# A change to a kernel

A Trainium2 kernel in raw Bass. Each change is traced through the code before it is run; then its result is given, and at the end why.

## The inputs

The reference program's inputs, by name, type and shape:

~~~text
x: float32 [128, 128, 256]
adj: bool [128, 128, 128]
L0_gnn_Wq: float32 [256, 256]
L0_gnn_Wk: float32 [256, 256]
L0_gnn_Wv: float32 [256, 256]
L0_gnn_Wo: float32 [256, 256]
L0_gnn_bo: float32 [256]
L1_gnn_Wq: float32 [256, 256]
L1_gnn_Wk: float32 [256, 256]
L1_gnn_Wv: float32 [256, 256]
L1_gnn_Wo: float32 [256, 256]
L1_gnn_bo: float32 [256]
L2_gnn_Wq: float32 [256, 256]
L2_gnn_Wk: float32 [256, 256]
L2_gnn_Wv: float32 [256, 256]
L2_gnn_Wo: float32 [256, 256]
L2_gnn_bo: float32 [256]
L3_gnn_map_w: float32 [256, 256]
L3_gnn_map_b: float32 [256]
L3_gnn_q_w: float32 [256, 256]
L3_gnn_q_b: float32 [256]
L3_gnn_k_w: float32 [256, 256]
L3_gnn_k_b: float32 [256]
L3_gnn_gcn_map_w: float32 [256, 256]
L3_gnn_gcn_map_b: float32 [256]
L3_gnn_gcn_W: float32 [32, 32]
~~~

## The kernel

This version passes the check below. Parts that the changes do not touch are left out, as marked.

~~~python
from contextlib import ExitStack
import concourse.bass as bass
from concourse import mybir
F32 = mybir.dt.float32
F32R = mybir.dt.float32r
BF16 = mybir.dt.bfloat16
U8 = mybir.dt.uint8
I32 = mybir.dt.int32
ALU = mybir.AluOpType
ACT = mybir.ActivationFunctionType
AX_X = mybir.AxisListType.X
P = 128
STREAMS = 2
GB = 2
MASKED = 2.0 ** 100
LN_EPS = 1e-5
HI, LO = 0, 1
SPLIT_PRODUCTS = [(HI, HI), (HI, LO), (LO, HI)]
def build(nc, x, adj, attn_w, attn_bo, gcn_w, gcn_cols, gcn_tail, out):
    B, N, D = x.shape
    LAYERS = attn_w.shape[0]
    H, DH = 4, 64
    GH, DK = 8, 32
    DC = D // P
    NT = B // (GB * STREAMS)
    GF = GB * D
    THRESHOLD = 0.1
    GSCALE = float(DK) ** -0.5
    NORM2_MIN = 1e-16
    assert N == P and DC == 2 and H * DH == D and GH * DK == D
    WQ, WK, WV, WO = range(4)
    WM, WMQ, WMK, WG = range(4)
    RAW_MT, RAW_M, RAW_QT, RAW_KT = range(4)
    with ExitStack() as ctx:
        def sb(name, shape, dt=F32):
            return ctx.enter_context(nc.sbuf_tensor(name, shape, dt))
        def sem(name):
            return ctx.enter_context(nc.semaphore(name))
        def sems(name):
            return [sem(f"{name}{s}") for s in range(STREAMS)]
# ... lines 41 to 44 left out
        ident = sb("ident", [P, P])
        ident_bf = sb("ident_bf", [P, P], BF16)
# ... lines 47 to 52 left out
        def per_stream(name, shape, dt=F32):
            return [sb(f"{name}{s}", shape, dt) for s in range(STREAMS)]
        stage = per_stream("stage", [P, GB, D])
# ... lines 56 to 58 left out
        xt = [[sb(f"xt_hi{s}", [P, DC, GB * N], F32R), sb(f"xt_lo{s}", [P, DC, GB * N], F32R)]
              for s in range(STREAMS)]
        ot = [[sb(f"ot_hi{s}", [P, DC, GB * N], F32R), sb(f"ot_lo{s}", [P, DC, GB * N], F32R)]
              for s in range(STREAMS)]
        qt = per_stream("qt", [P, DC, GB * N])
        kt = per_stream("kt", [P, DC, GB * N])
        v_rows = per_stream("v_rows", [P, GF])
        probs_all = sb("probs_all", [P, STREAMS, GB * H * N])
        probs_t_all = sb("probs_t_all", [P, STREAMS, 2, GB * H * N])
# ... lines 68 to 70 left out
        mask_raw = [mask_words[s][:].bitcast(U8) for s in range(STREAMS)]
        mask_add = per_stream("mask_add", [P, GB, N], BF16)
        neg_max = per_stream("neg_max", [P, 8])
        row_sum = per_stream("row_sum", [P, GB, GH])
# ... lines 75 to 80 left out
        mean_var = per_stream("mean_var", [P, GB, 2])
        log_var = per_stream("log_var", [P, GB])
        rstd = per_stream("rstd", [P, GB])
        RG = 2
        probs = [probs_all[:, s].rearrange("p (b h j) -> p b h j", b=GB, h=H) for s in range(STREAMS)]
        gates_t = [[probs_t_all[:, s, half].rearrange("p (b h i) -> p b h i", b=GB, h=H) for half in range(2)]
                   for s in range(STREAMS)]
        probs_t = [gates_t[s][0] for s in range(STREAMS)]
        flat = {name: [v[s][:].rearrange("p c n -> p (c n)") for s in range(STREAMS)]
                for name, v in (("m", m_rows), ("sq", square), ("q", qt), ("k", kt))}
        psum = [ctx.enter_context(nc.psum_tensor(f"psum{s}", [P, 4, 512], F32)) for s in range(STREAMS)]
        SC0, SC1, WK0, WK1 = range(4)
        x_mid = nc.dram_tensor("x_mid", [B, N, D], F32, kind="Internal").ap()
        FREED, FULL = 1, 2
        loaded = sems("loaded")
        mask_loaded = sems("mask_loaded")
        kept = sems("kept")
        stored = sems("stored")
        const_ready = sem("const_ready")
        ones_ready = sem("ones_ready")
        raw_loaded = sem("raw_loaded")
        bias_loaded = sem("bias_loaded")
        w_hi_ready = sem("w_hi_ready")
        w_split = sem("w_split")
        wo_split = sem("wo_split")
        mask_ready = sems("mask_ready")
        x_keep_ready = sems("x_keep_ready")
        xt_psum = sems("xt_psum")
        xt_hi_ready, xt_lo_ready = sems("xt_hi_ready"), sems("xt_lo_ready")
        q_psum, k_psum, v_psum = sems("q_psum"), sems("k_psum"), sems("v_psum")
        v_ready = sems("v_ready")
        scores_psum = sems("scores_psum")
        q_ready, k_ready = sems("q_ready"), sems("k_ready")
        max_ready = [sems(f"max{b}_ready") for b in range(GB)]
        exp_ready = [sems(f"exp{b}_ready") for b in range(GB)]
        rcp_ready = [sems(f"rcp{b}_ready") for b in range(GB)]
        probs_ready = [sems(f"probs{b}_ready") for b in range(GB)]
        pt_psum = [sems(f"pt{b}_psum") for b in range(GB)]
        pt_ready = [sems(f"pt{b}_ready") for b in range(GB)]
        o_psum = sems("o_psum")
        ot_hi_ready, ot_lo_ready = sems("ot_hi_ready"), sems("ot_lo_ready")
        wo_psum = sems("wo_psum")
        y_ready = sems("y_ready")
        bn_ready, mv_ready = sems("bn_ready"), sems("mv_ready")
        log_ready, rstd_ready = sems("log_ready"), sems("rstd_ready")
        x_done = sems("x_done")
        graph_raw_loaded = sem("graph_raw_loaded")
        gb_wide_ready = sem("gb_wide_ready")
        fused_psum, fused_hi_ready, fused_ready = sem("fused_psum"), sem("fused_hi_ready"), sem("fused_ready")
# ... lines 130 to 142 left out
        ATTN_ITS = LAYERS * NT
        block = ctx.enter_context(nc.Block())
        def graphs(t, s):
            return bass.ds(t * (STREAMS * GB) + s * GB, GB)
        def credit(eng, *families):
            for family in families:
                for one in family:
                    eng.sem_inc(one, 1)
        @block.sync
        def _(sp):
            for s in range(STREAMS):
                sp.sem_inc(stored[s], 16)
            def load(t, it, s, source):
                sp.wait_ge(xt_psum[s], it + FREED)
                sp.wait_ge(x_keep_ready[s], it + FREED)
                if source is x_mid:
                    sp.wait_ge(stored[s], (it - NT) * 16 + 32)
                sp.dma_start(stage[s][:], source[graphs(t, s), :, :].rearrange("b n d -> n b d")) \
                  .then_inc(loaded[s], 16)
                sp.wait_ge(mask_ready[s], it + FREED)
                sp.dma_start(mask_words[s][:], adj[graphs(t, s), :, :].rearrange("b i j -> i b j")) \
                  .then_inc(mask_loaded[s], 16)
            def store(t, it, s, target):
                sp.wait_ge(x_done[s], it + FULL)
                sp.wait_ge(stored[s], it * 16 + 16)
                sp.dma_start(target[graphs(t, s), :, :].rearrange("b n d -> n b d"),
                             x_new[s][:].rearrange("p (b d) -> p b d", b=GB)).then_inc(stored[s], 16)
            def load_raw(layer):
                if not isinstance(layer, int) or layer > 0:
                    sp.wait_ge(wo_split, layer)
                sp.dma_start(raw_w[:], attn_w[bass.ds(layer, 1)].rearrange("l m (c p) o -> p (l m) c o", p=P)) \
                  .then_inc(raw_loaded, 16)
            def load_bias(layer):
                for s in range(STREAMS):
                    sp.wait_ge(x_keep_ready[s], layer * NT + FREED)
                sp.dma_start(bias_rows[:], attn_bo[bass.ds(layer, 1)].rearrange("l p o -> p (l o)")) \
                  .then_inc(bias_loaded, 16)
            def store_both(layer, t):
                for s in range(STREAMS):
                    store(t, layer * NT + t, s, x_mid)
# ... lines 183 to 198 left out
            def load_graph_weights():
                sp.wait_ge(wo_split, LAYERS)
                sp.dma_start(raw_w[:], gcn_w[0:4].rearrange("m (c p) o -> p m c o", p=P)).then_inc(graph_raw_loaded, 16)
                sp.dma_start(raw_g[:], gcn_w[4].rearrange("(c p) o -> p c o", p=P)).then_inc(graph_raw_loaded, 16)
                sp.dma_start(cols[:], gcn_cols).then_inc(graph_raw_loaded, 16)
                sp.wait_ge(const_ready, 9)
                for r in range(P // DK):
                    sp.dma_start(tail_w[r * DK:(r + 1) * DK, r * DK:(r + 1) * DK], gcn_tail) \
                      .then_inc(graph_raw_loaded, 16)
# ... lines 208 to 212 left out
            def graph_load(t, s):
                sp.wait_ge(xt_psum[s], ATTN_ITS + t + FREED)
                sp.wait_ge(x_keep_ready[s], ATTN_ITS + FREED)
                sp.wait_ge(stored[s], (ATTN_ITS - NT + t) * 16 + 32)
                sp.dma_start(stage[s][:], x_mid[graphs(t, s), :, :].rearrange("b n d -> n b d")).then_inc(loaded[s], 16)
                sp.wait_ge(keep_ready[s], t + FREED)
                sp.wait_ge(mask_ready[s], ATTN_ITS + t + FREED)
                sp.dma_start(mask_words[s][:], adj[graphs(t, s), :, :].rearrange("b i j -> i b j")) \
                  .then_inc(mask_loaded[s], 16)
            def load_keep(t, s):
                sp.wait_ge(y_ready[s], ATTN_ITS + t + FREED)
                sp.dma_start(x_keep[s][:].rearrange("p (b d) -> p b d", b=GB),
                             x_mid[graphs(t, s), :, :].rearrange("b n d -> n b d")).then_inc(kept[s], 16)
# ... lines 226 to 245 left out
        def _(pool):
            credit(pool, mask_ready, x_keep_ready, keep_ready, x_done)
            pool.memset(ident[:], 0.0).then_inc(const_ready, 1)
            pool.wait_ge(const_ready, 1)
            pool.affine_select(out=ident[:], in_=ident[:], compare_op=ALU.not_equal, fill=1.0, base=0,
                               pattern=[[-1, P]], channel_multiplier=1).then_inc(const_ready, 1)
            pool.wait_ge(const_ready, 2)
            pool.tensor_copy(ident_bf[:], ident[:]).then_inc(const_ready, 1)
            pool.memset(tail_w[:], 0.0).then_inc(const_ready, 1)
            pool.memset(head_ones[:], 0.0).then_inc(const_ready, 1)
            pool.wait_ge(const_ready, 5)
            for r in range(P // DK):
                pool.memset(head_ones[r * DK:(r + 1) * DK, r * DK:(r + 1) * DK], 1.0).then_inc(const_ready, 1)
                pool.wait_ge(const_ready, 6 + r)
            def mask_term(it, s):
                landed, freed = it * 16 + 16, it + FREED
                pool.compute_val(landed)
                pool.compute_val(freed)
                pool.wait_ge(const_ready, 9)
                pool.wait_ge(mask_loaded[s], landed)
                pool.wait_ge(scores_psum[s], freed)
                pool.tensor_scalar(mask_add[s][:], mask_raw[s], -1.0, MASKED, ALU.add, ALU.mult) \
                    .then_inc(mask_ready[s], 1)
            def add_bias(it, s, layer):
                pool.wait_ge(bias_loaded, layer * 16 + 16)
                pool.wait_ge(loaded[s], it * 16 + 16)
                pool.wait_ge(y_ready[s], it + FREED)
                pool.tensor_tensor(x_keep[s][:].rearrange("p (b f) -> p b f", b=GB), stage[s][:],
                                   bias_rows[:].unsqueeze(1).to_broadcast([P, GB, D]), ALU.add) \
                    .then_inc(x_keep_ready[s], 1)
            def norm_rows(it, s):
                full, unstored = it + FULL, it * 16 + 16
                pool.compute_val(full)
                pool.compute_val(unstored)
                pool.wait_ge(const_ready, 9)
                pool.wait_ge(rstd_ready[s], full)
                pool.wait_ge(stored[s], unstored)
                for b in range(GB):
                    last = pool.tensor_scalar(x_new[s][:, b * D:(b + 1) * D], y_sum[s][:, b * D:(b + 1) * D],
                                              mean_var[s][:, b, 0:1], rstd[s][:, b:b + 1], ALU.subtract, ALU.mult)
                last.then_inc(x_done[s], 1)
            def attention(before, now, nxt, next_layer):
                for s, other, summed in ((0, 1, before), (1, 0, now)):
                    if nxt is not None:
                        mask_term(nxt, s)
                    if summed is not None:
                        norm_rows(summed, other)
                    if nxt is not None:
                        add_bias(nxt, s, next_layer)
# ... lines 295 to 307 left out
            def graph_masks(t, s):
                landed, summed, added = t * 16 + (ATTN_ITS * 16 + 16), t + (ATTN_ITS + FREED), t * 2 + FREED
                for count in (landed, summed, added):
                    pool.compute_val(count)
                pool.wait_ge(const_ready, 9)
                pool.wait_ge(mask_loaded[s], landed)
                pool.wait_ge(y_ready[s], summed)
# ... lines 315 to 320 left out
            def graph(now, nxt):
                for s in range(STREAMS):
                    if nxt is not None:
                        graph_masks(nxt, s)
                    if now is not None:
                        norm_rows(ATTN_ITS + now, s)
# ... lines 327 to 331 left out
        def _(pe):
            credit(pe, xt_psum, v_psum, scores_psum, *pt_psum, o_psum, wo_psum, g_pair_psum, *gt_psum)
            credit(pe, q_psum, k_psum, m_psum, ss_psum, g_out_psum, out_rows_psum)
            def split_product(dst, left, right):
                n = len(SPLIT_PRODUCTS) * DC
                for i, (a, b) in enumerate(SPLIT_PRODUCTS):
                    for c in range(DC):
                        k = i * DC + c
                        last = pe.matmul(dst, left[a](c), right[b](c), start=(k == 0), stop=(k == n - 1))
                return last
            def transpose_rows(s, bank, rows):
                for b in range(GB):
                    for c in range(DC):
                        o = c * GB * N + b * N
                        last = pe.transpose(psum[s][:, bank, o:o + N], rows[:, b, c * P:(c + 1) * P], ident[:])
                return last
            def project_t(s, bank, slot):
                for m in range(DC):
                    last = split_product(
                        psum[s][:, bank, m * GB * N:(m + 1) * GB * N],
                        [lambda c, w=w: w[:, slot, c, m * P:(m + 1) * P] for w in w_part],
                        [lambda c, v=v: v[:, c, :] for v in xt[s]])
                return last
            def project_rows(s, bank, left, slot):
                for b in range(GB):
                    last = split_product(
                        psum[s][:, bank, b * D:(b + 1) * D],
                        [lambda c, v=v: v[:, c, b * N:(b + 1) * N] for v in left],
                        [lambda c, w=w: w[:, slot, c, :] for w in w_part])
                return last
            def transpose_x(it, s):
                pe.wait_ge(loaded[s], it * 16 + 16)
                transpose_rows(s, SC1, stage[s]).then_inc(xt_psum[s], 1)
            def project_qk(it, s, layer):
                pe.wait_ge(w_split, layer + 1)
                pe.wait_ge(xt_hi_ready[s], it + FULL)
                pe.wait_ge(xt_lo_ready[s], it + FULL)
                project_t(s, WK1, WQ).then_inc(q_psum[s], 1)
                project_t(s, WK0, WK).then_inc(k_psum[s], 1)
            def project_v(it, s):
                pe.wait_ge(ot_hi_ready[s], it + FREED)
                pe.wait_ge(ot_lo_ready[s], it + FREED)
                project_rows(s, SC0, xt[s], WV).then_inc(v_psum[s], 1)
            def scores(it, s):
                pe.wait_ge(mask_ready[s], it + FULL)
                pe.wait_ge(q_ready[s], it + FULL)
                pe.wait_ge(k_ready[s], it + FULL)
                pe.wait_ge(v_ready[s], it + FULL)
                pe.wait_ge(y_ready[s], it + FREED)
                for r in range(RG):
                    pe.matmul(psum[s][:, SC0 + r, :].rearrange("p (c b j) -> p c b j", c=DC, b=GB), ident_bf[:],
                              mask_add[s][:].unsqueeze(1).to_broadcast([P, DC, GB, N]), start=True, stop=True)
                for c in range(DC):
                    for b in range(GB):
                        o = (c * GB + b) * N
                        for r in range(RG):
                            rows = slice(r * DH, (r + 1) * DH)
                            last = pe.matmul(psum[s][:, SC0 + r, o:o + N], qt[s][rows, c, b * N:(b + 1) * N],
                                             kt[s][rows, c, b * N:(b + 1) * N],
                                             start=False, stop=True, skip_group_check=True)
                last.then_inc(scores_psum[s], 1)
            def transpose_probs(it, s):
                for b in range(GB):
                    pe.wait_ge(probs_ready[b][s], it + FULL)
                    for h in range(H):
                        last = pe.transpose(psum[s][:, WK0 + b, h * N:(h + 1) * N], probs[s][:, b, h, :], ident[:])
                    last.then_inc(pt_psum[b][s], 1)
            def weighted_values(it, s):
                for r in range(RG):
                    pe.wait_ge(pt_ready[r][s], it + FULL)
                for c in range(DC):
                    for b in range(GB):
                        o = (c * GB + b) * N
                        for r in range(RG):
                            v = b * D + (c * RG + r) * DH
                            last = pe.matmul(psum[s][r * DH:(r + 1) * DH, SC0, o:o + N], v_rows[s][:, v:v + DH],
                                             probs_t[s][:, r, c * GB + b, :], start=True, stop=True)
                last.then_inc(o_psum[s], 1)
            def project_out(it, s, layer):
                pe.wait_ge(wo_split, layer + 1)
                pe.wait_ge(ot_hi_ready[s], it + FULL)
                pe.wait_ge(ot_lo_ready[s], it + FULL)
                project_rows(s, SC1, ot[s], WO).then_inc(wo_psum[s], 1)
            def attention(now, nxt, layer, next_layer):
                for s, other, ending in ((0, 1, now), (1, 0, nxt)):
                    if nxt is not None:
                        transpose_x(nxt, s)
                    if ending is not None:
                        scores(ending, other)
                    if now is not None:
                        weighted_values(now, s)
                    if nxt is not None:
                        project_qk(nxt, s, next_layer)
                    if now is not None:
                        project_out(now, s, layer)
                    if nxt is not None:
                        project_v(nxt, s)
                    if ending is not None:
                        transpose_probs(ending, other)
            def fuse_weights():
                bank = psum[0]
                pe.wait_ge(graph_raw_loaded, 16 * 7)
                pe.wait_ge(gb_wide_ready, 1)
                for i in range(2):
                    for m in range(DC):
                        for c in range(DC):
                            pe.matmul(bank[:, i, m * D:(m + 1) * D], raw_w[:, RAW_M, c, m * P:(m + 1) * P],
                                      raw_w[:, RAW_QT + i, c, :], start=(c == 0), stop=(c == DC - 1))
                for m in range(DC):
                    for c in range(DC):
                        o = m * D + c * P
                        pe.matmul(bank[:, 2, o:o + P], raw_g[:, c, m * P:(m + 1) * P], tail_w[:], start=True, stop=True)
                for i in range(2):
                    for m in range(DC):
                        for c in range(DC):
                            pe.matmul(bank[:, 3, i * DC + m:i * DC + m + 1], raw_w[:, RAW_QT + i, c, m * P:(m + 1) * P],
                                      cols[:, 0, c:c + 1], start=(c == 0), stop=(c == DC - 1))
                for c in range(DC):
                    last = pe.matmul(bank[:, 3, P + c * P:P + (c + 1) * P], gb_wide[:, c, :], tail_w[:],
                                     start=True, stop=True)
                last.then_inc(fused_psum, 1)
            def graph_transpose_x(t, s):
                pe.wait_ge(loaded[s], (ATTN_ITS + t) * 16 + 16)
                transpose_rows(s, 3, stage[s]).then_inc(xt_psum[s], 1)
            def graph_project_m(t, s):
                pe.wait_ge(xt_hi_ready[s], ATTN_ITS + t + FULL)
                pe.wait_ge(xt_lo_ready[s], ATTN_ITS + t + FULL)
                project_t(s, 3, WM).then_inc(m_psum[s], 1)
            def graph_project_q(t, s):
                project_t(s, 0, WMQ).then_inc(q_psum[s], 1)
            def graph_project_k(t, s):
                project_t(s, 1, WMK).then_inc(k_psum[s], 1)
            def square_sums(t, s):
                pe.wait_ge(scaled_ready[s], t + FREED)
                pe.wait_ge(sq_ready[s], t + FULL)
                for c in range(DC):
                    last = pe.matmul(psum[s][:, 2, c * GB * N:(c + 1) * GB * N], head_ones[:], square[s][:, c, :],
                                     start=True, stop=True)
                last.then_inc(ss_psum[s], 1)
            def graph_values(t, s):
                pe.wait_ge(m_ready[s], t + FULL)
                project_rows(s, 3, xt[s], WG).then_inc(v_psum[s], 1)
            def graph_pairs(t, s, half):
                if half == 0:
                    pe.wait_ge(mask_ready[s], ATTN_ITS + t + FULL)
                    pe.wait_ge(q_ready[s], ATTN_ITS + t + FULL)
                    pe.wait_ge(k_ready[s], ATTN_ITS + t + FULL)
                    pe.wait_ge(n_ready[s], t + FULL)
                    pe.wait_ge(v_ready[s], ATTN_ITS + t + FULL)
                else:
                    for p in range(2):
# ... lines 483 to 492 left out
                last.then_inc(g_pair_psum[s], 1)
            def transpose_gates(t, s, half, p):
                pe.wait_ge(gate_ready[p][s], t * 2 + half + FULL)
                for i in range(4):
                    last = pe.transpose(psum[s][:, p, i * N:(i + 1) * N], probs[s][:, p, i, :], ident[:])
                last.then_inc(gt_psum[p][s], 1)
            def gated_values(t, s):
                for p in range(2):
                    pe.wait_ge(gt_ready[p][s], t * 2 + 1 + FULL)
                for half in range(2):
                    for b in range(GB):
                        for r in range(4):
                            p, q = divmod(r, 2)
                            v = b * D + (4 * half + r) * DK
                            o = (half * GB + b) * N
                            last = pe.matmul(psum[s][r * DK:(r + 1) * DK, 2, o:o + N], v_rows[s][:, v:v + DK],
                                             gates_t[s][half][:, p, q * GB + b, :], start=True, stop=True)
                last.then_inc(g_out_psum[s], 1)
            def transpose_out(t, s):
                pe.wait_ge(out_t_ready[s], t + FULL)
                for b in range(GB):
                    for c in range(DC):
                        o = b * D + c * P
                        last = pe.transpose(psum[s][:, 2, o:o + P], out_t[s][:, c, b * N:(b + 1) * N], ident[:])
                last.then_inc(out_rows_psum[s], 1)
            def graph(now, nxt):
                for s, other, ending in ((0, 1, now), (1, 0, nxt)):
# ... lines 520 to 543 left out
                    if nxt is not None:
                        graph_project_q(nxt, s)
                        graph_values(nxt, s)
            pe.wait_ge(const_ready, 9)
            attention(None, 0, 0, 0)
            attention(0, 1, 0, 0)
            with pe.Fori(0, LAYERS - 1) as layer:
                first, after = layer * NT, layer * NT + NT
                with pe.Fori(1, NT - 1) as t:
                    attention(first + t, first + t + 1, layer, layer)
                attention(after - 1, after, layer, layer + 1)
                attention(after, after + 1, layer + 1, layer + 1)
            first = (LAYERS - 1) * NT
            with pe.Fori(1, NT - 1) as t:
                attention(first + t, first + t + 1, LAYERS - 1, LAYERS - 1)
            attention(ATTN_ITS - 1, None, LAYERS - 1, None)
            for s in range(STREAMS):
# ... lines 561 to 564 left out
            with pe.Fori(0, NT - 1) as t:
                graph(t, t + 1)
            graph(NT - 1, None)
        @block.scalar
        def _(act):
            credit(act, xt_hi_ready, v_ready, *exp_ready, pt_ready[1], ot_hi_ready, log_ready, rstd_ready,
                   m_ready, sq_ready, ss_log_ready, inv_norm_ready, out_t_ready, q_ready, gt_ready[1])
            def split_hi(it, s, bank):
                act.wait_ge(xt_psum[s], it + FULL)
                act.wait_ge(v_psum[s], it + FREED)
                act.activation(xt[s][HI][:].rearrange("p c n -> p (c n)"), psum[s][:, bank, :], ACT.Copy) \
                   .then_inc(xt_hi_ready[s], 1)
            def q_out(it, s):
                act.wait_ge(q_psum[s], it + FULL)
                act.wait_ge(scores_psum[s], it + FREED)
                act.activation(flat["q"][s], psum[s][:, WK1, :], ACT.Copy, scale=float(DH) ** -0.5) \
                   .then_inc(q_ready[s], 1)
            def v_out(it, s):
                act.wait_ge(v_psum[s], it + FULL)
                act.wait_ge(o_psum[s], it + FREED)
                act.activation(v_rows[s][:], psum[s][:, SC0, :], ACT.Copy).then_inc(v_ready[s], 1)
            def exps(it, s, b):
                act.wait_ge(max_ready[b][s], it + FULL)
                act.wait_ge(pt_psum[b][s], it + FREED)
                for h in range(H):
                    last = act.activation(probs[s][:, b, h, :], psum[s][:, SC0 + b, h * N:(h + 1) * N], ACT.Exp,
                                          bias=neg_max[s][:, b * H + h:b * H + h + 1],
                                          accum_out=row_sum[s][:, b, h:h + 1])
                last.then_inc(exp_ready[b][s], 1)
            def pt1(it, s):
                act.wait_ge(pt_psum[1][s], it + FULL)
                act.activation(probs_t[s][:, 1].rearrange("p h i -> p (h i)"), psum[s][:, WK1, :], ACT.Copy) \
                   .then_inc(pt_ready[1][s], 1)
            def ot_hi(it, s):
                act.wait_ge(o_psum[s], it + FULL)
                act.wait_ge(wo_psum[s], it + FREED)
                act.activation(ot[s][HI][:].rearrange("p c n -> p (c n)"), psum[s][:, SC0, :], ACT.Copy) \
                   .then_inc(ot_hi_ready[s], 1)
            def rstd_of(it, s):
                act.wait_ge(mv_ready[s], it + FULL)
                act.activation(log_var[s][:], mean_var[s][:, :, 1], ACT.Ln, bias=eps_col[:, 0:1]) \
                   .then_inc(log_ready[s], 1)
                act.wait_ge(log_ready[s], it + FULL)
                act.activation(rstd[s][:], log_var[s][:], ACT.Exp, scale=-0.5).then_inc(rstd_ready[s], 1)
            def attention(before, now, nxt):
                for s, other, ending, summed in ((0, 1, now, before), (1, 0, nxt, now)):
                    if now is not None:
                        pt1(now, s)
                    if nxt is not None:
                        split_hi(nxt, s, SC1)
                    if ending is not None:
                        exps(ending, other, 0)
                    if now is not None:
                        ot_hi(now, s)
                    if ending is not None:
                        exps(ending, other, 1)
                    if nxt is not None:
                        q_out(nxt, s)
                    if summed is not None:
                        rstd_of(summed, other)
                    if nxt is not None:
                        v_out(nxt, s)
            def m_out(t, s):
                act.wait_ge(m_psum[s], t + FULL)
                act.wait_ge(g_pair_psum[s], t * 2 + FREED)
                for c in range(DC):
                    last = act.activation(m_rows[s][:, c, :], psum[s][:, 3, c * GB * N:(c + 1) * GB * N], ACT.Identity,
                                          bias=cols[:, 0, c:c + 1])
                last.then_inc(m_ready[s], 1)
            def m_square(t, s):
                act.wait_ge(m_ready[s], t + FULL)
                act.wait_ge(n_ready[s], t + FREED)
                act.activation(flat["sq"][s], flat["m"][s], ACT.Square).then_inc(sq_ready[s], 1)
            def graph_q(t, s):
                act.wait_ge(q_psum[s], ATTN_ITS + t + FULL)
                act.wait_ge(g_pair_psum[s], t * 2 + FREED)
                for c in range(DC):
                    last = act.activation(qt[s][:, c, :], psum[s][:, 0, c * GB * N:(c + 1) * GB * N], ACT.Identity,
                                          bias=fused_b[:, 0, c:c + 1])
                last.then_inc(q_ready[s], 1)
            def graph_k(t, s):
                act.wait_ge(k_psum[s], ATTN_ITS + t + FULL)
                act.wait_ge(g_pair_psum[s], t * 2 + FREED)
                for c in range(DC):
                    last = act.activation(kt[s][:, c, :], psum[s][:, 1, c * GB * N:(c + 1) * GB * N], ACT.Identity,
                                          bias=fused_b[:, 1, c:c + 1])
                last.then_inc(k_ready[s], 1)
            def inverse_norms(t, s):
                act.wait_ge(ss_ready[s], t + FULL)
                act.activation(flat["sq"][s], flat["sq"][s], ACT.Ln).then_inc(ss_log_ready[s], 1)
                act.wait_ge(ss_log_ready[s], t + FULL)
                act.activation(flat["sq"][s], flat["sq"][s], ACT.Exp, scale=-0.5).then_inc(inv_norm_ready[s], 1)
            def graph_exps(t, s, half, p):
                act.wait_ge(max_ready[p][s], ATTN_ITS + t * 2 + half + FULL)
                if half == 0:
                    act.wait_ge(y_ready[s], ATTN_ITS + t + FREED)
                else:
                    act.wait_ge(gt_psum[p][s], t * 2 + half + FREED)
                for q in range(2):
                    for b in range(GB):
# ... lines 665 to 668 left out
                    last.then_inc(exp_ready[p][s], 1)
            def gt1(t, s, half):
                act.wait_ge(gt_psum[1][s], t * 2 + half + FULL)
                act.activation(gates_t[s][half][:, 1].rearrange("p r i -> p (r i)"), psum[s][:, 1, :], ACT.Copy) \
                   .then_inc(gt_ready[1][s], 1)
            def out_copy(t, s):
                act.wait_ge(g_out_psum[s], t + FULL)
                act.wait_ge(out_rows_psum[s], t + FREED)
                act.activation(out_t[s][:].rearrange("p c n -> p (c n)"), psum[s][:, 2, :], ACT.Copy) \
                   .then_inc(out_t_ready[s], 1)
# ... lines 679 to 709 left out
            with act.Fori(0, LAYERS - 1) as layer:
                first, after = layer * NT, layer * NT + NT
                with act.Fori(1, NT - 1) as t:
                    attention(first + t - 1, first + t, first + t + 1)
                attention(after - 2, after - 1, after)
                attention(after - 1, after, after + 1)
            first = (LAYERS - 1) * NT
            with act.Fori(1, NT - 1) as t:
                attention(first + t - 1, first + t, first + t + 1)
            attention(ATTN_ITS - 2, ATTN_ITS - 1, None)
            rstd_of(ATTN_ITS - 1, 1)
            act.wait_ge(graph_raw_loaded, 16 * 7)
            graph(None, 0)
            with act.Fori(0, NT - 1) as t:
                graph(t, t + 1)
            graph(NT - 1, None)
        @block.vector
        def _(dve):
            credit(dve, xt_lo_ready, *max_ready, *rcp_ready, *probs_ready, pt_ready[0], ot_lo_ready, y_ready, bn_ready,
                   mv_ready, ss_ready, n_ready, k_ready, *gate_ready, gt_ready[0], scale_step, scaled_ready)
            def split_lo(it, s, bank):
                dve.wait_ge(xt_hi_ready[s], it + FULL)
                dve.tensor_tensor(xt[s][LO][:].rearrange("p c n -> p (c n)"), psum[s][:, bank, :],
                                  xt[s][HI][:].rearrange("p c n -> p (c n)").bitcast(F32), ALU.subtract) \
                   .then_inc(xt_lo_ready[s], 1)
            def k_out(it, s):
                dve.wait_ge(k_psum[s], it + FULL)
                dve.wait_ge(scores_psum[s], it + FREED)
                dve.tensor_copy(flat["k"][s], psum[s][:, WK0, :]).then_inc(k_ready[s], 1)
            def maxima(it, s, b):
                dve.wait_ge(scores_psum[s], it + FULL)
                dve.wait_ge(exp_ready[b][s], it + FREED)
                dve.tensor_reduce(neg_max[s][:, b * H:(b + 1) * H],
                                  psum[s][:, SC0 + b, :].rearrange("p (h j) -> p h j", h=H),
                                  AX_X, ALU.max, negate=True).then_inc(max_ready[b][s], 1)
            def normalise(it, s, b):
                r = rcp[s][:, b * H:(b + 1) * H]
                dve.wait_ge(exp_ready[b][s], it + FULL)
                dve.reciprocal(r, row_sum[s][:, b, 0:H]).then_inc(rcp_ready[b][s], 1)
                dve.wait_ge(rcp_ready[b][s], it + FULL)
                dve.tensor_tensor(probs[s][:, b], probs[s][:, b], r.unsqueeze(2).to_broadcast([P, H, N]), ALU.mult) \
                   .then_inc(probs_ready[b][s], 1)
            def pt0(it, s):
                dve.wait_ge(pt_psum[0][s], it + FULL)
                dve.tensor_copy(probs_t[s][:, 0].rearrange("p h i -> p (h i)"), psum[s][:, WK0, :]) \
                   .then_inc(pt_ready[0][s], 1)
            def ot_lo(it, s):
                dve.wait_ge(ot_hi_ready[s], it + FULL)
                dve.tensor_tensor(ot[s][LO][:].rearrange("p c n -> p (c n)"), psum[s][:, SC0, :],
                                  ot[s][HI][:].rearrange("p c n -> p (c n)").bitcast(F32), ALU.subtract) \
                   .then_inc(ot_lo_ready[s], 1)
            def residual(it, s):
                dve.wait_ge(wo_psum[s], it + FULL)
                dve.wait_ge(x_keep_ready[s], it + FULL)
                dve.wait_ge(x_done[s], it + FREED)
                dve.tensor_tensor(y_sum[s][:], psum[s][:, SC1, :], x_keep[s][:], ALU.add).then_inc(y_ready[s], 1)
            def statistics(it, s):
                dve.wait_ge(y_ready[s], it + FULL)
                for b in range(GB):
                    last = dve.bn_stats(bn[s][:, b, :], y_sum[s][:, b * D:(b + 1) * D])
                last.then_inc(bn_ready[s], 1)
                dve.wait_ge(ones_ready, 1)
                dve.wait_ge(bn_ready[s], it + FULL)
                for b in range(GB):
                    last = dve.bn_aggr(mean_var[s][:, b, :], bn[s][:, b, :])
                last.then_inc(mv_ready[s], 1)
            def attention(before, now, nxt):
                for s, other, ending, summed in ((0, 1, now, before), (1, 0, nxt, now)):
                    if now is not None:
                        pt0(now, s)
                    if nxt is not None:
                        split_lo(nxt, s, SC1)
                    if ending is not None:
                        maxima(ending, other, 0)
                        maxima(ending, other, 1)
                    if summed is not None:
                        statistics(summed, other)
                    if ending is not None:
                        normalise(ending, other, 0)
                    if now is not None:
                        ot_lo(now, s)
                    if ending is not None:
                        normalise(ending, other, 1)
                    if nxt is not None:
# ... lines 794 to 796 left out
            def split_weights(slots, count, done):
                hi = w_part[HI][:, slots].rearrange("p m c o -> p (m c o)")
                lo = w_part[LO][:, slots].rearrange("p m c o -> p (m c o)")
                raw = raw_w[:, slots].rearrange("p m c o -> p (m c o)")
                dve.tensor_copy(hi, raw).then_inc(w_hi_ready, 1)
                dve.wait_ge(w_hi_ready, count)
                dve.tensor_tensor(lo, raw, hi.bitcast(F32), ALU.subtract).then_inc(done, 1)
            def split_qkv(layer):
                dve.wait_ge(raw_loaded, layer * 16 + 16)
                for s in range(STREAMS):
                    dve.wait_ge(v_psum[s], layer * NT + FREED)
                split_weights(slice(WQ, WO), layer * 2 + 1, w_split)
            def split_out(layer):
                for s in range(STREAMS):
                    dve.wait_ge(wo_psum[s], layer * NT + FREED)
                split_weights(slice(WO, WO + 1), layer * 2 + 2, wo_split)
            def split_fused():
# ... lines 814 to 817 left out
                dve.tensor_scalar(flat_w[HI][:, WMQ, :], bank[:, 0, :], GSCALE, None, ALU.mult)
                dve.tensor_copy(flat_w[HI][:, WMK:WG + 1, :], bank[:, 1:3, :]).then_inc(fused_hi_ready, 1)
                for c in range(DC):
                    dve.tensor_scalar(fused_b[:, 0, c:c + 1], bank[:, 3, c:c + 1], cols[:, 1, c:c + 1], GSCALE,
# ... lines 822 to 829 left out
                dve.tensor_tensor(flat_w[LO][:, WMK:WG + 1, :], bank[:, 1:3, :],
                                  flat_w[HI][:, WMK:WG + 1, :].bitcast(F32), ALU.subtract).then_inc(fused_ready, 1)
                dve.wait_ge(fused_ready, 1)
            def norm_guard(t, s):
                dve.wait_ge(ss_psum[s], t + FULL)
                dve.tensor_scalar(flat["sq"][s], psum[s][:, 2, :], NORM2_MIN, None, ALU.max).then_inc(ss_ready[s], 1)
            def normalised(t, s):
                dve.wait_ge(inv_norm_ready[s], t + FULL)
                dve.tensor_tensor(flat["m"][s], flat["m"][s], flat["sq"][s], ALU.mult).then_inc(n_ready[s], 1)
            def graph_v(t, s):
                dve.wait_ge(v_psum[s], ATTN_ITS + t + FULL)
                dve.wait_ge(g_out_psum[s], t + FREED)
                dve.tensor_tensor(v_rows[s][:].rearrange("p (b f) -> p b f", b=GB),
                                  psum[s][:, 3, :].rearrange("p (b f) -> p b f", b=GB),
                                  bias_rows[:].unsqueeze(1).to_broadcast([P, GB, D]), ALU.add).then_inc(v_ready[s], 1)
            def graph_maxima(t, s, half, p):
                dve.wait_ge(g_pair_psum[s], t * 2 + half + FULL)
                dve.wait_ge(exp_ready[p][s], ATTN_ITS + (t * 2 + half) * 2 + FREED)
                dve.tensor_reduce(neg_max[s][:, p * 4:(p + 1) * 4].rearrange("p (q b) -> p q b", q=2),
                                  psum[s][:, 2 * p:2 * p + 2, 0:GB * N].rearrange("p q (b j) -> p q b j", b=GB),
                                  AX_X, ALU.max, negate=True).then_inc(max_ready[p][s], 1)
            def gate(t, s, half, p):
                for q in range(2):
                    dve.wait_ge(exp_ready[p][s], ATTN_ITS + (t * 2 + half) * 2 + q + FULL)
                    for b in range(GB):
                        i, h, o = q * GB + b, 4 * half + 2 * p + q, (GB + b) * N
                        last = dve.scalar_tensor_tensor(probs[s][:, p, i, :], psum[s][:, 2 * p + q, o:o + N], THRESHOLD,
                                                        probs[s][:, p, i, :], ALU.is_gt, ALU.mult,
                                                        accum_out=gate_sum[s][:, b, h:h + 1])
                last.then_inc(gate_ready[p][s], 1)
            def gt0(t, s, half):
                dve.wait_ge(gt_psum[0][s], t * 2 + half + FULL)
                dve.tensor_copy(gates_t[s][half][:, 0].rearrange("p r i -> p (r i)"), psum[s][:, 0, :]) \
                   .then_inc(gt_ready[0][s], 1)
            def output_scale(t, s):
                for b in range(GB):
                    dve.wait_ge(gate_ready[b][s], t * 2 + 1 + FULL)
                dve.tensor_tensor(total[s][:], gate_sum[s][:].rearrange("p b h -> p (b h)"),
                                  row_sum[s][:].rearrange("p b h -> p (b h)"), ALU.add).then_inc(scale_step[s], 1)
                dve.wait_ge(scale_step[s], t * 3 + FULL)
                dve.reciprocal(rcp[s][:], total[s][:]).then_inc(scale_step[s], 1)
                dve.wait_ge(scale_step[s], t * 3 + 1 + FULL)
                dve.wait_ge(keep_ready[s], t + FULL)
                dve.tensor_tensor(total[s][:].rearrange("p (b h) -> p b h", b=GB),
                                  rcp[s][:].rearrange("p (b h) -> p b h", b=GB),
                                  keep[s][:].to_broadcast([P, GB, GH]), ALU.mult).then_inc(scale_step[s], 1)
            def output_rows(t, s):
                scaled = probs_all[:, s, 0:GF]
                dve.wait_ge(scale_step[s], t * 3 + 2 + FULL)
                dve.wait_ge(out_rows_psum[s], t + FULL)
                dve.tensor_tensor(scaled.rearrange("p (h d) -> p h d", d=DK),
                                  psum[s][:, 2, :].rearrange("p (h d) -> p h d", d=DK),
                                  total[s][:].unsqueeze(2).to_broadcast([P, GB * GH, DK]), ALU.mult) \
                   .then_inc(scaled_ready[s], 1)
            def output_sum(t, s):
                scaled = probs_all[:, s, 0:GF]
                dve.wait_ge(scaled_ready[s], t + FULL)
                dve.wait_ge(kept[s], t * 16 + 16)
                dve.wait_ge(x_done[s], ATTN_ITS + t + FREED)
                dve.scalar_tensor_tensor(y_sum[s][:], scaled, 0.0, x_keep[s][:], ALU.max, ALU.add) \
                   .then_inc(y_ready[s], 1)
# ... lines 891 to 955 left out
def kernel(x, adj, **w):
# ... lines 957 to 959 left out
    def arr(name):
        return np.asarray(w[name])
    x = np.ascontiguousarray(np.asarray(x))
    D = x.shape[2]
    P = 128
# ... lines 965 to 977 left out
    args = [nc.dram_tensor(f"in_{n}", a.shape, mybir.dt.from_np(a.dtype), kind="ExternalInput").ap()
            for n, a in arrays.items()]
    out = nc.dram_tensor("out", x.shape, F32, kind="ExternalOutput").ap()
# ... lines 981 to 984 left out
~~~

## The check

Each version is built for the chip and then run in the instruction-level simulator with its race detector on. The run must end, and the outputs must be finite and agree with the reference within bounds. A version can fail by a data race, a semaphore race, a deadlock, NaN or inf, wrong values, a read of memory that it has not written, or a refusal by the build. The simulator fills memory that was never written with NaN and refuses most reads of bytes that still belong to an earlier tile.

## Change 1, to the kernel above

~~~diff
--- before.py
+++ after.py
@@ -90,6 +90,9 @@
                 for name, v in (("m", m_rows), ("sq", square), ("q", qt), ("k", kt))}
         psum = [ctx.enter_context(nc.psum_tensor(f"psum{s}", [P, 4, 512], F32)) for s in range(STREAMS)]
         SC0, SC1, WK0, WK1 = range(4)
+        HP = P // 2
+        def halves(flat_ap):
+            return flat_ap.rearrange("p (g a i) -> p a g i", a=2, i=HP)
         x_mid = nc.dram_tensor("x_mid", [B, N, D], F32, kind="Internal").ap()
         FREED, FULL = 1, 2
         loaded = sems("loaded")
@@ -359,28 +362,40 @@
                         [lambda c, v=v: v[:, c, b * N:(b + 1) * N] for v in left],
                         [lambda c, w=w: w[:, slot, c, :] for w in w_part])
                 return last
+            def transpose_half(s, bank, o, rows, a):
+                half = slice(a * HP, (a + 1) * HP)
+                return pe.transpose(psum[s][:, bank + a, o * HP:(o + 1) * HP], rows[half], ident[half, half])
             def transpose_x(it, s):
                 pe.wait_ge(loaded[s], it * 16 + 16)
-                transpose_rows(s, SC1, stage[s]).then_inc(xt_psum[s], 1)
+                pe.wait_ge(const_ready, 9)
+                for b in range(GB):
+                    for c in range(DC):
+                        for a in range(2):
+                            last = transpose_half(s, SC0, c * GB + b, stage[s][:, b, c * P:(c + 1) * P], a)
+                last.then_inc(xt_psum[s], 1)
             def project_qk(it, s, layer):
                 pe.wait_ge(w_split, layer + 1)
                 pe.wait_ge(xt_hi_ready[s], it + FULL)
                 pe.wait_ge(xt_lo_ready[s], it + FULL)
                 project_t(s, WK1, WQ).then_inc(q_psum[s], 1)
-                project_t(s, WK0, WK).then_inc(k_psum[s], 1)
+                project_t(s, SC0, WK).then_inc(k_psum[s], 1)
             def project_v(it, s):
                 pe.wait_ge(ot_hi_ready[s], it + FREED)
                 pe.wait_ge(ot_lo_ready[s], it + FREED)
-                project_rows(s, SC0, xt[s], WV).then_inc(v_psum[s], 1)
+                project_rows(s, WK0, xt[s], WV).then_inc(v_psum[s], 1)
             def scores(it, s):
                 pe.wait_ge(mask_ready[s], it + FULL)
                 pe.wait_ge(q_ready[s], it + FULL)
                 pe.wait_ge(k_ready[s], it + FULL)
                 pe.wait_ge(v_ready[s], it + FULL)
                 pe.wait_ge(y_ready[s], it + FREED)
-                for r in range(RG):
-                    pe.matmul(psum[s][:, SC0 + r, :].rearrange("p (c b j) -> p c b j", c=DC, b=GB), ident_bf[:],
-                              mask_add[s][:].unsqueeze(1).to_broadcast([P, DC, GB, N]), start=True, stop=True)
+                for first in range(2):
+                    for r in range(RG):
+                        a = r if first == 0 else 1 - r
+                        half = slice(a * HP, (a + 1) * HP)
+                        pe.matmul(psum[s][:, SC0 + r, :].rearrange("p (c b j) -> p c b j", c=DC, b=GB), ident_bf[half, :],
+                                  mask_add[s][half].unsqueeze(1).to_broadcast([HP, DC, GB, N]),
+                                  start=(first == 0), stop=True, skip_group_check=True)
                 for c in range(DC):
                     for b in range(GB):
                         o = (c * GB + b) * N
@@ -391,11 +406,13 @@
                                              start=False, stop=True, skip_group_check=True)
                 last.then_inc(scores_psum[s], 1)
             def transpose_probs(it, s):
-                for b in range(GB):
-                    pe.wait_ge(probs_ready[b][s], it + FULL)
+                for r in range(RG):
+                    pe.wait_ge(probs_ready[r][s], it + FULL)
+                    pe.wait_ge(const_ready, 9)
                     for h in range(H):
-                        last = pe.transpose(psum[s][:, WK0 + b, h * N:(h + 1) * N], probs[s][:, b, h, :], ident[:])
-                    last.then_inc(pt_psum[b][s], 1)
+                        last = [transpose_half(s, WK0, r * H + h, probs[s][:, r, h, :], a) for a in range(2)]
+                for a in range(2):
+                    last[a].then_inc(pt_psum[a][s], 1)
             def weighted_values(it, s):
                 for r in range(RG):
                     pe.wait_ge(pt_ready[r][s], it + FULL)
@@ -404,7 +421,7 @@
                         o = (c * GB + b) * N
                         for r in range(RG):
                             v = b * D + (c * RG + r) * DH
-                            last = pe.matmul(psum[s][r * DH:(r + 1) * DH, SC0, o:o + N], v_rows[s][:, v:v + DH],
+                            last = pe.matmul(psum[s][r * DH:(r + 1) * DH, WK0, o:o + N], v_rows[s][:, v:v + DH],
                                              probs_t[s][:, r, c * GB + b, :], start=True, stop=True)
                 last.then_inc(o_psum[s], 1)
             def project_out(it, s, layer):
@@ -574,6 +591,12 @@
                 act.wait_ge(v_psum[s], it + FREED)
                 act.activation(xt[s][HI][:].rearrange("p c n -> p (c n)"), psum[s][:, bank, :], ACT.Copy) \
                    .then_inc(xt_hi_ready[s], 1)
+            def split_halves_hi(it, s):
+                act.wait_ge(xt_psum[s], it + FULL)
+                act.wait_ge(v_psum[s], it + FREED)
+                act.activation(halves(xt[s][HI][:].rearrange("p c n -> p (c n)")),
+                               psum[s][:, SC0:SC0 + 2, 0:GB * P].rearrange("p a (g i) -> p a g i", i=HP), ACT.Copy) \
+                   .then_inc(xt_hi_ready[s], 1)
             def q_out(it, s):
                 act.wait_ge(q_psum[s], it + FULL)
                 act.wait_ge(scores_psum[s], it + FREED)
@@ -582,10 +605,10 @@
             def v_out(it, s):
                 act.wait_ge(v_psum[s], it + FULL)
                 act.wait_ge(o_psum[s], it + FREED)
-                act.activation(v_rows[s][:], psum[s][:, SC0, :], ACT.Copy).then_inc(v_ready[s], 1)
+                act.activation(v_rows[s][:], psum[s][:, WK0, :], ACT.Copy).then_inc(v_ready[s], 1)
             def exps(it, s, b):
                 act.wait_ge(max_ready[b][s], it + FULL)
-                act.wait_ge(pt_psum[b][s], it + FREED)
+                act.wait_ge(pt_psum[1][s], it + FREED)
                 for h in range(H):
                     last = act.activation(probs[s][:, b, h, :], psum[s][:, SC0 + b, h * N:(h + 1) * N], ACT.Exp,
                                           bias=neg_max[s][:, b * H + h:b * H + h + 1],
@@ -593,12 +616,13 @@
                 last.then_inc(exp_ready[b][s], 1)
             def pt1(it, s):
                 act.wait_ge(pt_psum[1][s], it + FULL)
-                act.activation(probs_t[s][:, 1].rearrange("p h i -> p (h i)"), psum[s][:, WK1, :], ACT.Copy) \
+                act.activation(halves(probs_t_all[:, s, 0])[:, 1], psum[s][:, WK1, :].rearrange("p (g i) -> p g i", i=HP),
+                               ACT.Copy) \
                    .then_inc(pt_ready[1][s], 1)
             def ot_hi(it, s):
                 act.wait_ge(o_psum[s], it + FULL)
                 act.wait_ge(wo_psum[s], it + FREED)
-                act.activation(ot[s][HI][:].rearrange("p c n -> p (c n)"), psum[s][:, SC0, :], ACT.Copy) \
+                act.activation(ot[s][HI][:].rearrange("p c n -> p (c n)"), psum[s][:, WK0, :], ACT.Copy) \
                    .then_inc(ot_hi_ready[s], 1)
             def rstd_of(it, s):
                 act.wait_ge(mv_ready[s], it + FULL)
@@ -611,7 +635,7 @@
                     if now is not None:
                         pt1(now, s)
                     if nxt is not None:
-                        split_hi(nxt, s, SC1)
+                        split_halves_hi(nxt, s)
                     if ending is not None:
                         exps(ending, other, 0)
                     if now is not None:
@@ -732,10 +756,16 @@
                 dve.tensor_tensor(xt[s][LO][:].rearrange("p c n -> p (c n)"), psum[s][:, bank, :],
                                   xt[s][HI][:].rearrange("p c n -> p (c n)").bitcast(F32), ALU.subtract) \
                    .then_inc(xt_lo_ready[s], 1)
+            def split_halves_lo(it, s):
+                dve.wait_ge(xt_hi_ready[s], it + FULL)
+                dve.tensor_tensor(halves(xt[s][LO][:].rearrange("p c n -> p (c n)")),
+                                  psum[s][:, SC0:SC0 + 2, 0:GB * P].rearrange("p a (g i) -> p a g i", i=HP),
+                                  halves(xt[s][HI][:].rearrange("p c n -> p (c n)")).bitcast(F32), ALU.subtract) \
+                   .then_inc(xt_lo_ready[s], 1)
             def k_out(it, s):
                 dve.wait_ge(k_psum[s], it + FULL)
                 dve.wait_ge(scores_psum[s], it + FREED)
-                dve.tensor_copy(flat["k"][s], psum[s][:, WK0, :]).then_inc(k_ready[s], 1)
+                dve.tensor_copy(flat["k"][s], psum[s][:, SC0, :]).then_inc(k_ready[s], 1)
             def maxima(it, s, b):
                 dve.wait_ge(scores_psum[s], it + FULL)
                 dve.wait_ge(exp_ready[b][s], it + FREED)
@@ -751,11 +781,11 @@
                    .then_inc(probs_ready[b][s], 1)
             def pt0(it, s):
                 dve.wait_ge(pt_psum[0][s], it + FULL)
-                dve.tensor_copy(probs_t[s][:, 0].rearrange("p h i -> p (h i)"), psum[s][:, WK0, :]) \
+                dve.tensor_copy(halves(probs_t_all[:, s, 0])[:, 0], psum[s][:, WK0, :].rearrange("p (g i) -> p g i", i=HP)) \
                    .then_inc(pt_ready[0][s], 1)
             def ot_lo(it, s):
                 dve.wait_ge(ot_hi_ready[s], it + FULL)
-                dve.tensor_tensor(ot[s][LO][:].rearrange("p c n -> p (c n)"), psum[s][:, SC0, :],
+                dve.tensor_tensor(ot[s][LO][:].rearrange("p c n -> p (c n)"), psum[s][:, WK0, :],
                                   ot[s][HI][:].rearrange("p c n -> p (c n)").bitcast(F32), ALU.subtract) \
                    .then_inc(ot_lo_ready[s], 1)
             def residual(it, s):
@@ -778,7 +808,7 @@
                     if now is not None:
                         pt0(now, s)
                     if nxt is not None:
-                        split_lo(nxt, s, SC1)
+                        split_halves_lo(nxt, s)
                     if ending is not None:
                         maxima(ending, other, 0)
                         maxima(ending, other, 1)
~~~

### Trace

1. Hunks in diff order.
 - `HP`=64 and `halves` are added: `(g a i)` viewed as `a g i`.
 - PE `transpose_half`: a 64-row transpose into bank `bank + a`, columns `o*64`. `transpose_x` now uses SC0 and SC1 and adds a `const_ready` wait.
 - K projection moves WK0→SC0; V projection moves SC0→WK0.
 - `scores`: each mask matmul becomes two 64-row matmuls per bank.
 - `transpose_probs`: banks WK0+a, `pt_psum[a]` raised after both r.
 - `weighted_values` moves SC0→WK0.
 - ACT: `split_halves_hi` (SC0, SC1), `v_out` and `ot_hi` from WK0, `exps` waits `pt_psum[1]`, `pt1` writes the a=1 half.
 - DVE: `split_halves_lo`, `k_out` from SC0, `pt0` writes the a=0 half, `ot_lo` from WK0.

2. Is `halves` the right layout? For xt the flat row is (c b n), 512 wide, so g = c*2+b (4), a, i (64). `transpose_half(s, SC0, c * GB + b, ...)` puts rows a*64.. at columns g*64 of bank a, 0 to 255, matching `0:GB * P`. For probs, g = r*4+h (8), so g*64 reaches 512, exactly one bank. `probs_t_all[:, s, 0]` is 1024 wide, and `probs_t[s][:, r, h]` is its (b h i) view. The values land correctly.

3. Operands. `rows[half]` is [64,128] and `ident[half, half]` is [64,64], both starting at partition 0 or 64; the output is [128,64]. The start partitions match, as the Trainium skill's tensor engine page asks of row tiles. The split reads use three free dimensions, and the skill's DVE page gives tensor_tensor three 3-D patterns, with partitions encoded apart. Only one tensor input comes from PSUM. F32R bitcast to F32 keeps the size.

4. Could `transpose_x(it, 0)` overwrite scores in SC0 that `exps` still reads? The PE earlier ran `transpose_probs(it-1, 0)`, which waits `probs_ready[r]` for r=0 and 1 at it-1 FULL. DVE raises those after `exp_ready`, and ACT's exps follow `max_ready`. Both SC banks are read out. The older residual read of SC1 is covered by `y_ready` in `scores(it-1, 0)`.

5. K in SC0: `project_qk` waits `xt_hi_ready` and `xt_lo_ready` at it FULL, so both split reads are over. SC0 is next written by `scores(it, 0)`, which waits `k_ready` it FULL. `project_out(it-1)` into SC1 comes after the same split waits.

6. WK0 chain: pt half 0 is read by `pt0`, closed by `pt_ready[0]` in `weighted_values`; o is read by `ot_hi` and `ot_lo`, closed by `project_v`'s waits at it+FREED; V is read by `v_out`, closed by `v_ready` in `scores`, before `transpose_probs`. WK1: `pt1` is closed by `pt_ready[1]`, Q by `q_ready`. These hold for it=0 through the credits, for a middle trip, and for the last trip, where no nxt exists.

7. Semaphores. At it=0, `pt_psum[0]` and `pt_psum[1]` hold the credit 1, so `exps` passes FREED=1. After `transpose_probs(0, s)` both are 2, so `pt0` and `pt1` pass. `last` after r=1, h=3 is the a=0 and a=1 pair; each raises its own semaphore once. `exps(1, s, 0)` needs `pt_psum[1]`=2, raised after all reads of probs. Matmuls complete in issue order, so a=1's last covers all 16 transposes.

8. Deadlock? `transpose_probs` now holds `pt_psum[0]` until `probs_ready[1]`. DVE issues `normalise(ending, other, 1)` before the next half's `pt0`, so no cycle closes. `const_ready` reaches 9 (five steps plus four `head_ones` blocks) and PE waits for it at the start. Lines 794 to 796, holding the rest of DVE's attention, are left out, so their placement of `k_out` is not judged.

9. Does the mask value survive? `start=(first == 0)` clears the bits of the bank and writes `ident_bf[half,:].T @ mask_add[half]`: the mask in one 64-row half, zeros in the other. The second, start=False, adds the other half. For SC1 the order is a=1, then a=0. The sum equals the full mask, so values are right if the writes do not overlap.

10. Do those writes stay apart? The issue order is: #1 rows 0-63 to SC0; #2 rows 64-127 to SC1; #3 rows 64-127 to SC0; #4 rows 0-63 to SC1. Each has N=512 and writes all four quadrants. #1 and #3 are two row tiles writing the same bank, and #2 and #4 likewise. No wait stands between them. The skill's PSUM page says different row tiles may not access one bank at the same time, that software must synchronise them, and that such a pair was measured to raise a collision.

11. Does row-tile occupancy order them anyway? #3 uses the same rows as #2, and #2 starts only a few nanoseconds after #1 with the same length, so #1 is probably nearly done when #3 starts. The same page also says matmul PSUM writes land in issue order. That is timing and program order, yet the collision was measured for plain PE streams. No line makes #3 depend on #1's completion.

12. What follows in the same function? After #3 (rows 64-127, SC0) and #4 (rows 0-63, SC1), the first score matmul with r=0 is rows 0-63 into SC0, start=False; r=1 is rows 64-127 into SC1. Again both banks change row tile with no wait. The former version used a 128-row mask, which occupies every row tile, and then kept row tile r in bank SC0+r.

13. Do the transposes share this? `transpose_half` keeps a with bank `bank + a`, in both SC and WK, so each row tile has its own bank. The work between is full-row. Only the mask loop crosses, through `a = r if first == 0 else 1 - r`.

14. Weighing. The bank moves, layouts, counts and waits close. The one open place is the second mask round of `scores`, where row tiles 0 and 64 write one bank with only queue order between them, on the first call for each stream. Whether the race detector treats queue order as enough across row tiles is the uncertainty; the documented rule says it is not. The forecast is a PSUM bank conflict between PE writes, with passing a substantial alternative.

Verdict before the run: it fails with a data race (chance of passing: 45 in 100).

### Result

The version failed with a data race.

~~~text
PsumBankConflict: PSUM bank conflict (core 0): PE WRITE(psum0) and the earlier PE WRITE(psum0) both use PSUM bank 0, partitions 0-31, and nothing orders them: the earlier instruction is PE instruction #53 and engine PE is only synchronized with PE instructions through #44. PSUM collision: two Tensor Engine matmuls from different row tiles (stationary operands at SBUF partitions 0 and 64, tiling mode 64x128) write the same PSUM bank quadrant (partitions 0-127 and 0-127) without ordering. The PE array runs different row tiles of one tiling mode concurrently; on trn2 this is NRT error 1004 (PSUM_COLLISION) at 4 or more fp32 columns per matmul and silently wrong sums at 1-2 columns.
Prior Instruction I-1005 :  PE Matmult wait:S[y_ready0]>=1 out=[dt.float32@psum0_set:[[2048, 128], [1, 512]]] in=[dt.bfloat16@mask_add0_set:[[256, 64], [0, 2], [1, 256]], dt.bfloat16@ident_bf_set:[[128, 64], [1, 128]]] start_tensor_calc=True stop_tensor_calc=True tile_size=(64, 128) tile_position=(0, 0) 
Current Instruction I-1007 :  PE Matmult out=[dt.float32@psum0_set:[[2048, 128], [1, 512]]] in=[dt.bfloat16@mask_add0_set+16384:[[256, 64], [0, 2], [1, 256]], dt.bfloat16@ident_bf_set+8192:[[128, 64], [1, 128]]] start_tensor_calc=False stop_tensor_calc=True tile_size=(64, 128) tile_position=(64, 0) 
~~~

## Trying a fix

Step 10 found it: its writes #1 and #3 are I-1005 (PE #53, tile (0, 0)) and I-1007 (tile (64, 0)), both in psum0 bank 0. Step 12's change into the score matmuls needs curing too. A full-row mask per bank removes both changes.

~~~diff
--- before.py
+++ after.py
@@ -390,11 +390,7 @@
                 pe.wait_ge(v_ready[s], it + FULL)
                 pe.wait_ge(y_ready[s], it + FREED)
-                for first in range(2):
-                    for r in range(RG):
-                        a = r if first == 0 else 1 - r
-                        half = slice(a * HP, (a + 1) * HP)
-                        pe.matmul(psum[s][:, SC0 + r, :].rearrange("p (c b j) -> p c b j", c=DC, b=GB), ident_bf[half, :],
-                                  mask_add[s][half].unsqueeze(1).to_broadcast([HP, DC, GB, N]),
-                                  start=(first == 0), stop=True, skip_group_check=True)
+                for r in range(RG):
+                    pe.matmul(psum[s][:, SC0 + r, :].rearrange("p (c b j) -> p c b j", c=DC, b=GB), ident_bf[:],
+                              mask_add[s][:].unsqueeze(1).to_broadcast([P, DC, GB, N]), start=True, stop=True)
                 for c in range(DC):
                     for b in range(GB):
~~~

Each score bank takes one 128-row mask write, then score matmuls of row tile r only, as in the passing kernel. The half-row transposes keep tile a in bank SC0+a or WK0+a, and the moved K, V and output banks stay closed by the existing waits. No count changes. The remaining risk is a second fault in the new bank layout that the early stop hid, or one resting on left-out lines; the recount of printed waits finds none. Chance of passing: 88 in 100.

The patched version passed the check.

The run confirms that the one-matmul mask per bank passes the check; the patched version was not run on a chip. The patch cures the fault: in neither bank do the mask and the score matmuls come from different row tiles of one tiling mode. It gives up the half-row masks of `scores`, one part of the change, while the half-row transposes and the moved K, V and output banks stay.

## Why change 1 failed

The deciding rule is in the Trainium skill's PSUM page and in the message: different row tiles may not write one bank and quadrant at the same time, and software must order them. Before the change the mask matmuls used all 128 rows (`ident_bf[:]`), which kept this loop to one matmul per bank and free of row tiles. A chip is exposed too: the page gives error 1004 as measured at four or more fp32 columns, and these matmuls write 512. That this pair overlaps on a chip is not run.

The trace in hindsight. The forecast was right, and step 10 decided it. Step 12 holds as well: the score matmuls would have changed row tile in both banks again, so a wait between the two mask rounds alone would not have been enough. Step 13 kept the transposes apart by bank, and the patched version passed with them unchanged. Its sentence that the work between is full-row does not hold for banks SC0 and SC1: the score matmuls that run there before the next `transpose_x` take 64 rows each. They keep row tile r in bank `SC0 + r`, as the transposes keep row tile a in bank `SC0 + a`, so the transposes still share no bank with another row tile's score matmuls.

The result settles step 14's doubt: queue order is not enough across row tiles. Step 8 left lines 794 to 796 unjudged; the pass of the patched version shows no fault there.

To carry over. When matmuls of different row tiles of one tiling mode write the same quadrant of one PSUM bank, whether they accumulate or not, check that something beyond issue order on the PE queue, such as a wait, orders the two writes, or give each row tile its own bank.
